# A change to a kernel

A Trainium2 kernel in raw Bass. Each change is traced through the code before it is run; then its result is given, and at the end why.

## The inputs

From the reference program:

~~~python
kernel_name = 'mk_flamingo_gated_d1_seqx_r2_d109e3'
~~~

The reference program's inputs, by name, type and shape:

~~~text
x: float32 [8, 512, 2048]
ctx_4096: float32 [8, 512, 2048]
mask_Bx1x4096_ff1: float32 [8, 1, 2048]
g_xattn: float32 [1]
g_ffn: float32 [1]
L0_xattn_Wq: float32 [256, 512]
L0_xattn_bq: float32 [256]
L0_xattn_Wk: float32 [256, 512]
L0_xattn_bk: float32 [256]
L0_xattn_Wv: float32 [256, 512]
L0_xattn_bv: float32 [256]
L0_xattn_Wo: float32 [512, 256]
L0_xattn_bo: float32 [512]
L0_ffn_W_res: float32 [16, 2048]
L0_ffn_W_pre: float32 [4, 2048]
L0_ffn_W_post: float32 [4, 2048]
L0_ffn_H_res_base: float32 [4, 4]
L0_ffn_H_pre_base: float32 [4]
L0_ffn_H_post_base: float32 [4]
L0_ffn_gate: float32 [1]
L0_ffn_W_branch: float32 [512, 512]
~~~

## The kernel

This version passes the check below. Parts that the changes do not touch are left out, as marked.

~~~python
from contextlib import ExitStack
import concourse.bass as bass
from concourse import mybir
F32 = mybir.dt.float32
BF16 = mybir.dt.bfloat16
ALU = mybir.AluOpType
ACT = mybir.ActivationFunctionType
AX = mybir.AxisListType
P = 128
B, D, S = 8, 512, 2048
W = 128
HEADS, DH = 8, 32
E = HEADS * DH
DT = D // P
ET = E // P
HPT = P // DH
CH = 4 * W
NC = S // CH
WPC = CH // W
UPC = WPC * ET
UNITS = NC * UPC
NG = B * NC
NU = B * UNITS
SCALE = float(DH) ** -0.5
NEG = -float(2 ** 40)
LN_EPS = 1e-5
RMS_EPS = 1.1920929e-07
N = 4
C = S // N
NL = 32
ITERS = 50
TAU = 0.1
SEG = 10
LG = 4
ROWS = 3 * DH
STACKED = 16 * (6 * HPT + 1)
SC = S // P
RETURNS = range(SEG, ITERS, SEG)
SMALL = 10 + 3 * len(RETURNS)
FIRST, LAST = -2 * UPC, NU + UNITS + 8
T_AT = 6
STAT_AT = 8
SELECT_AT = 11
SINK_AT = 12
SINK_PER_STEP = 3
XPRE_AT = [26, 28, 30, 32]
OUT_AT = [29, 31, 33, 35]
XS_AT = 3
XS = DT * 4
def ffn_step(g):
    f = (g - T_AT) // UNITS - 1
    return f, g - UNITS * (f + 1)
def chunk_step(g):
    return g // UPC, g % UPC
def project_at(g):
    G, r = chunk_step(g)
    made = []
    if 0 <= G + 1 < NG:
        made += {0: [("q", G + 1, 0)], 1: [("q", G + 1, 1)], 2: [("k", G + 1, 0)], 3: [("k", G + 1, 1)],
                 6: [("v", G + 1, 0)], 7: [("v", G + 1, 1)]}.get(r, [])
    if 0 <= G - 1 < NG and r in (4, 5):
        made += [("o", G - 1, 2 * (r - 4)), ("o", G - 1, 2 * (r - 4) + 1)]
    return made
def banked_at(g):
    made = project_at(g)
    if g == -1:
        made.append(("csum", 0, 0))
    f, e = ffn_step(g)
    if 0 <= f < B:
        if T_AT <= e < T_AT + SC // LG:
            made += [("t", f, LG * (e - T_AT) + j) for j in range(LG)]
        if e == SELECT_AT:
            made.append(("sel", f, 0))
        if e - 1 in XPRE_AT:
            made.append(("pre", f, XPRE_AT.index(e - 1)))
    return made
BANKED = [x for g in range(FIRST, LAST) for x in banked_at(g)]
PLACE = {x: n for n, x in enumerate(BANKED)}
ORDINAL = {}
_seen = {}
# ... lines 81 to 83 left out
def bcast(ap, axis, n):
    ap = ap.unsqueeze(axis)
    shape = list(ap.shape)
    shape[axis] = n
    return ap.broadcast_to(shape)
class Chain:
    def __init__(self, eng, sem):
        self.eng, self.sem, self.n = eng, sem, 0
    def link(self, ins):
        self.n += 1
        ins.then_inc(self.sem, 1)
        self.eng.wait_ge(self.sem, self.n)
def program(nc, x, ctx4, mask_bc, mask_t, gates, wq_t, bq, wk_t, bk, wv_t, bv, wo_t, bo, wf_t, base,
            w_branch, ident, stack_i, eye4, out):
    with ExitStack() as ctx:
        def sb(name, shape, dt=F32):
            return ctx.enter_context(nc.sbuf_tensor(name, shape, dt))
        def ps(name):
            return ctx.enter_context(nc.psum_tensor(name, [P, 512], F32))
        def sem(name):
            return ctx.enter_context(nc.semaphore(name))
# ... lines 105 to 165 left out
        pre = sb("pre", [P, DT, N])
        post = sb("post", [P, DT, N])
        ffw = sb("ffw", [P, LG + 2, 512])
        otile = ffw[:, 0:N, :]
# ... lines 170 to 176 left out
        f1 = ps("f1")
        def bank(what):
            return pool_ps[PLACE[what] % 3]
# ... lines 180 to 227 left out
        x1_added = [sem(f"x1_added{i}") for i in range(2)]
        bias_ready = sem("bias_ready")
        lg_full = sem("lg_full")
        lg_copied = sem("lg_copied")
        small_req = sem("small_req")
        small_done = sem("small_done")
        xp_first = sem("xp_first")
        xpre_ready = sem("xpre_ready")
        y_full = sem("y_full")
        coef_ready = sem("coef_ready")
        acc_ready = sem("acc_ready")
        out_ready = sem("out_ready")
        out_stored = [sem(f"out_stored{i}") for i in range(2)]
        dve_setup = sem("dve_setup")
        dve_att = sem("dve_att")
        dve_ffn = sem("dve_ffn")
        xr = x.rearrange("b (t p) s -> b p t s", p=P)
        cr = ctx4.rearrange("b (t p) s -> b p t s", p=P)
        outr = out.rearrange("b (t p) s -> b t p s", p=P)
        SMALL_LOADS = [(bq_sb[:], bq), (bk_sb[:], bk), (bv_sb[:], bv), (bo_sb[:], bo), (base_sb[:], base),
                       (id_sb[:], ident), (sti[:], stack_i), (eye_sb[:], eye4), (gate_sb[:], gates)]
        block = ctx.enter_context(nc.Block())
        def cols(G):
            return slice(G % NC * CH, (G % NC + 1) * CH)
        def o_part(G, et, m):
            both = o_sb[:, G % 2, et, :].bitcast(BF16)
            return both[:, m * CH:(m + 1) * CH]
        def place(k):
            G, r = divmod(k, UPC)
            return G, r // ET, r % ET
        def sink_steps(e):
            its = [1 + SINK_PER_STEP * (e - SINK_AT) + part for part in range(SINK_PER_STEP)]
            return [it if e >= SINK_AT and it < ITERS else None for it in its]
        @block.sync
        def _(sp):
            def load_xc(G):
                sp.dma_start(xc[:], xr[G // NC, :, :, cols(G)]).then_inc(xc_loaded, 16)
            def load_ctx(G):
                sp.dma_start(ctx_raw[:], cr[G // NC, :, :, cols(G)]).then_inc(ctx_loaded, 16)
            def load_mask(G):
                sp.dma_start(maskbc[:, G % NC, :], mask_bc[G // NC:G // NC + 1, cols(G)].broadcast_to([P, CH])
                             ).then_inc(mask_loaded[G % NC], 16)
            def load_maskt(b):
                sp.dma_start(maskt[:, b % 2, :], mask_t[b]).then_inc(maskt_loaded[b % 2], 16)
            def load_xs(b, p):
                q = XS * (b - 1) + p
                if q >= 2:
                    sp.wait_ge(xs_taken, q - 1)
                t, j = divmod(p, 4)
                sp.dma_start(xs[:, q % 2, :], xr[b, :, t, j * 512:(j + 1) * 512]).then_inc(xs_loaded[q % 2], 16)
            def stack(G, dst, blocks):
                for r, (src, part) in enumerate(blocks):
                    for h in range(HPT):
                        sp.dma_start(dst[r * DH:(r + 1) * DH, G % 2, :, h, :],
                                     src[h * DH:(h + 1) * DH, part, :, :]).then_inc(stack_loaded[G % 2], 16)
            def load_w(i, src, loaded):
                sp.dma_start(w_raw[i].rearrange("p (t e) -> p t e", t=src.shape[0] // P),
                             src.rearrange("(t p) e -> p t e", p=P)).then_inc(loaded, 16)
            def load_x0(t):
                sp.dma_start(x1[1][:, t, :], xr[0, :, t, :]).then_inc(x0_loaded[t], 16)
# ... lines 288 to 295 left out
            load_xc(0)
            for G in range(NC - 1):
                load_mask(G)
            load_maskt(0)
# ... lines 300 to 304 left out
            sp.dma_start(wb[:], w_branch.rearrange("(t p) e -> p t e", p=P)).then_inc(ffn_loaded, 16)
            for g in range(FIRST, NU):
                G, r = chunk_step(g)
                b, u = divmod(g, UNITS)
                if r == 0 and 1 <= G + 2 < NG:
                    sp.wait_ge(x_split, DT * (G + 2))
                    load_xc(G + 2)
                if g >= 0 and u < XS and b + 1 < B:
                    load_xs(b + 1, u)
                if r == 2 and 0 <= G + 1 < NG:
                    sp.wait_ge(qk_ready, 4 * (G + 1) + 2)
                    stack(G + 1, q_st, ((q_hl, 0), (q_hl, 1), (q_hl, 0)))
                if r == 4 and 0 <= G + 1 < NG:
                    sp.wait_ge(qk_ready, 4 * (G + 1) + 4)
                    stack(G + 1, k_st, ((k_hl, 0), (k_hl, 0), (k_hl, 1)))
                    sp.wait_ge(negrow_ready, G + 2)
                    sp.dma_start(k_st[ROWS:ROWS + 1, (G + 1) % 2].rearrange("p t h j -> p (t h) j"),
                                 bcast(neg_row[:], 1, HEADS)).then_inc(stack_loaded[(G + 1) % 2], 16)
                if r == 5 and 1 <= G + 2 < NG:
                    sp.wait_ge(ctx_split, G + 2)
                    load_ctx(G + 2)
                if r == 6 and NC <= G + 4 and G + 3 < NG:
                    if G > 0:
                        sp.wait_ge(wo_read, DT * G)
                    load_mask(G + 3)
                if u == UPC + 6 and g >= 0 and b + 2 < B:
                    sp.wait_ge(bias_ready, b + 1)
                    load_maskt(b + 2)
        @block.gpsimd
        def _(pool):
            def norm_x(G, t):
                if t == 0:
                    pool.wait_ge(xc_loaded, 16 * (G + 1))
                    pool.wait_ge(xstat_ready, G // NC + 1)
                nc.gpsimd.tensor_scalar(xc[:, t, :], xc[:, t, :], ra[:, 2, t:t + 1], ra[:, 4, t:t + 1],
                                        ALU.mult, ALU.add).then_inc(x_norm, 1)
            def split_x(G, t):
                pool.wait_ge(x_norm, DT * G + t + 1)
                pool.wait_ge(x_hi, DT * G + t + 1)
                nc.gpsimd.tensor_tensor(x_hl[:, 1, t, :], xc[:, t, :], x_hl[:, 0, t, :], ALU.subtract
                                        ).then_inc(x_split, 1)
            def split_ctx(G, t):
                pool.wait_ge(ctx_hi, DT * G + t + 1)
                ins = nc.gpsimd.tensor_tensor(ctx_hl[:, 1, t, :], ctx_raw[:, t, :], ctx_hl[:, 0, t, :], ALU.subtract)
                if t == DT - 1:
                    ins.then_inc(ctx_split, 1)
            def add_x(G, h):
                pool.wait_ge(wo_read, DT * G + 2 * h + 2)
                if G:
                    pool.wait_ge(x1_added[h], 16 * G)
                b = G // NC
                pool.dma_start(x1[b % 2][:, 2 * h:2 * h + 2, cols(G)], xr[b, :, 2 * h:2 * h + 2, cols(G)],
                               accum_op=ALU.add).then_inc(x1_added[h], 16)
            def store(f, t, pair):
                pool.wait_ge(out_ready, f * (2 * DT) + 2 * t + pair + 1)
                half = slice(2 * pair * C, 2 * (pair + 1) * C)
                pool.dma_start(outr[f, t, :, half], otile[:, 2 * pair:2 * pair + 2, :].rearrange("p n c -> p (n c)")
                               ).then_inc(out_stored[pair], 16)
            pool.memset(q_st[ROWS:ROWS + 1], 1.0).then_inc(zeroed, 1)
            pool.wait_ge(zeroed, 1)
            for g in range(FIRST, LAST):
                G, r = chunk_step(g)
                if 0 <= G + 2 < NG and r >= 4:
                    split_x(G + 2, r - 4)
                if 0 <= G + 2 < NG and 3 <= r < 3 + DT:
                    norm_x(G + 2, r - 3)
                if 0 <= G + 1 < NG and 1 <= r <= DT:
                    split_ctx(G + 1, r - 1)
                if 0 <= G - 1 < NG and r in (5, 6):
                    add_x(G - 1, r - 5)
                f, e = ffn_step(g)
                if 0 <= f < B:
                    for t in range(DT):
                        for pair in range(2):
                            if e == OUT_AT[t] + pair:
                                store(f, t, pair)
            for pair in range(2):
                pool.wait_ge(out_stored[pair], 16 * DT * B)
        @block.tensor
        def _(pe):
            PARTS = ((0, 0), (0, 1), (1, 0))
            def bank_free(what):
                n = PLACE[what]
                if n < 3:
                    return
                kind, c, i = BANKED[n - 3]
                if kind == "q":
                    pe.wait_ge(qk_ready, 4 * c + i + 1)
                elif kind == "k":
                    pe.wait_ge(qk_ready, 4 * c + 2 + i + 1)
                elif kind == "v":
                    pe.wait_ge(v_ready, 2 * c + i + 1)
                elif kind == "o":
                    pe.wait_ge(wo_read, DT * c + i + 1)
                elif kind == "t":
                    pe.wait_ge(t_copied, SC * c + i + 1)
                elif kind == "sel":
                    pe.wait_ge(sel_read, c + 1)
                elif kind == "pre":
                    pe.wait_ge(xt_copied, DT * c + i + 1)
                else:
                    pe.wait_ge(csum_read, 1)
            def project_x(what):
                kind, G, i = what
                w = {"q": wq, "k": wk}[kind]
                if i == 0 and kind == "q":
                    pe.wait_ge(x_split, DT * (G + 1))
                if G == 0 and i == 0:
                    pe.wait_ge(w_split, 1 if kind == "q" else 2)
                for t in range(DT):
                    for a, m in PARTS:
                        ins = nc.tensor.matmul(bank(what)[:], w[:, a, t, i * P:(i + 1) * P], x_hl[:, m, t, :],
                                               start=(t == 0 and a + m == 0), stop=(t == DT - 1 and a == 1))
                ins.then_inc(bank_full, 1)
# ... lines 419 to 432 left out
            def output(what):
                kind, G, t = what
                if t == 0:
                    pe.wait_ge(gelu_done, ET * (G + 1))
                if t == 0 and G == 0:
                    pe.wait_ge(w_split, 4)
                for et in range(ET):
                    for a, m in PARTS:
                        ins = nc.tensor.matmul(bank(what)[:], wo[:, a, et, t * P:(t + 1) * P], o_part(G, et, m),
                                               start=(et == 0 and a + m == 0), stop=(et == ET - 1 and a == 1))
                ins.then_inc(bank_full, 1)
            def sum_w(what):
                pe.wait_ge(ffn_loaded, 32)
                pe.wait_ge(consts_ready, 1)
                for k in range(SC):
                    ins = nc.tensor.matmul(bank(what)[:, 0:NL], ones[:], wf[:, k, :], start=(k == 0),
                                           stop=(k == SC - 1))
                ins.then_inc(bank_full, 1)
            def transpose_x(what):
                kind, f, k = what
                if k % LG == 0:
                    for h in range(2):
                        pe.wait_ge(x1_added[h], 16 * (NC * f + k // LG + 1))
                if f == 0 and k == 0:
                    pe.wait_ge(small_loaded, 16 * len(SMALL_LOADS))
                for t in range(DT):
                    ins = nc.tensor.transpose(bank(what)[:, t * P:(t + 1) * P], x1[f % 2][:, t, k * P:(k + 1) * P],
                                              id_sb[:])
                ins.then_inc(bank_full, 1)
            def select(what):
                kind, f, i = what
                pe.wait_ge(lg_copied, f + 1)
                for t in range(DT):
                    ins = nc.tensor.matmul(bank(what)[:, t * NL:(t + 1) * NL], lgs[:, t * P:(t + 1) * P], sti[:],
                                           start=True, stop=True)
                ins.then_inc(bank_full, 1)
            def transpose_pre(what):
                kind, f, t = what
                pe.wait_ge(xpre_ready, DT * f + t + 1)
                for j in range(C // P):
                    ins = nc.tensor.transpose(bank(what)[:, j * P:(j + 1) * P], xpre[:, j * P:(j + 1) * P], id_sb[:])
                ins.then_inc(bank_full, 1)
# ... lines 475 to 510 left out
                                     probs[:, k % 2, h * W:(h + 1) * W], start=True, stop=True)
                for h in range(HPT):
                    rows = slice(h * DH, (h + 1) * DH)
                    ins = nc.tensor.matmul(av_ps[rows, W:2 * W], ones[:, 0:DH],
                                           probs[:, k % 2, h * W:(h + 1) * W], start=True, stop=True)
                ins.then_inc(av_full, 1)
            def logits(f, n):
                pe.wait_ge(t_copied, SC * f + LG * (n + 1))
                if f and n == 0:
                    pe.wait_ge(out_ready, f * (2 * DT))
                for j in range(LG):
                    ins = nc.tensor.matmul(f1[j * NL:(j + 1) * NL, :], wf[:, LG * n + j, :], ffw[:, j, :],
                                           start=(n == 0), stop=(n == SC // LG - 1))
                ins.then_inc(lg_full, 1)
            def branch(f, t):
                pe.wait_ge(xt_copied, DT * f + t + 1)
                if t:
                    pe.wait_ge(out_ready, f * (2 * DT) + 2 * t)
                for j in range(C // P):
                    ins = nc.tensor.matmul(f1[:], xpt[:, j * P:(j + 1) * P], wb[:, j, :],
                                           start=(j == 0), stop=(j == C // P - 1))
                ins.then_inc(y_full, 1)
            for g in range(FIRST, LAST):
                if 0 <= g < NU:
                    scores(g)
                if 0 <= g - 1 < NU:
                    scores_t(g - 1)
                if 0 <= g - 2 < NU:
                    values(g - 2)
                f, e = ffn_step(g)
                if 0 <= f < B:
                    if T_AT < e <= T_AT + SC // LG:
                        logits(f, e - T_AT - 1)
                    if e in OUT_AT:
                        branch(f, OUT_AT.index(e))
                for what in banked_at(g):
                    bank_free(what)
                    if what[0] in "qk":
                        project_x(what)
                    elif what[0] == "v":
                        project_ctx(what)
                    elif what[0] == "o":
                        output(what)
                    elif what[0] == "t":
                        transpose_x(what)
                    elif what[0] == "sel":
                        select(what)
                    elif what[0] == "pre":
                        transpose_pre(what)
                    else:
                        sum_w(what)
        @block.scalar
        def _(act):
            def hi_ctx(G, t):
                if t == 0:
                    act.wait_ge(ctx_loaded, 16 * (G + 1))
                    if G:
                        act.wait_ge(bank_full, PLACE["v", G - 1, 1] + 1)
                nc.scalar.activation(ctx_hl[:, 0, t, :], ctx_raw[:, t, :], ACT.Copy).then_inc(ctx_hi, 1)
            def hi_x(G, t):
                act.wait_ge(x_norm, DT * G + t + 1)
                if t == 0 and G:
                    act.wait_ge(bank_full, PLACE["k", G - 1, 1] + 1)
                nc.scalar.activation(x_hl[:, 0, t, :], xc[:, t, :], ACT.Copy).then_inc(x_hi, 1)
            def xstat(b):
                act.wait_ge(var_ready, b + 1)
                nc.scalar.activation(ra[:, 1, :], ra[:, 0, :], ACT.Ln).then_inc(rs_act, 1)
                act.wait_ge(rs_act, 2 * b + 1)
                nc.scalar.activation(ra[:, 3, :], ra[:, 1, :], ACT.Exp, scale=-0.5).then_inc(rs_act, 1)
            def read_qk(what):
                kind, G, i = what
                act.wait_ge(bank_full, PLACE[what] + 1)
                if i == 0 and kind == "q" and G:
                    act.wait_ge(stack_loaded[(G - 1) % 2], STACKED * ((G - 1) // 2 + 1))
                dst, bias = {"q": (q_hl, bq_sb), "k": (k_hl, bk_sb)}[kind]
                nc.scalar.activation(dst[:, 0, i, :], bank(what)[:], ACT.Identity, bias=bias[:, i:i + 1]
                                     ).then_inc(qk_hi, 1)
            def read_v(what):
                kind, G, i = what
                act.wait_ge(bank_full, PLACE[what] + 1)
                if i == 0 and G >= 2:
                    act.wait_ge(av_full, UPC * (G - 1))
                nc.scalar.activation(v_t[:, G % 2, 2 * i:2 * i + 2, :].rearrange("p w e -> p (w e)"), bank(what)[:],
                                     ACT.Copy).then_inc(v_ready, 1)
            def exp_scores(k):
                b, w = divmod(k // ET, S // W)
                if k % UNITS == 0:
                    act.wait_ge(bias_ready, b + 1)
                act.wait_ge(st_full, k + 1)
                if k >= 2:
                    act.wait_ge(av_full, k - 1)
                nc.scalar.activation(probs[:, k % 2, :], st_ps[k % 2][:], ACT.Exp,
                                     bias=key_bias[:, b % 2, w:w + 1], scale=SCALE).then_inc(exp_done, 1)
            def inverse_den(k):
                act.wait_ge(av_full, k + 1)
                if k >= 2:
                    act.wait_ge(o_done, k - 1)
                nc.scalar.activation(lnden[:, k % 2, :], av_ps[:, W:2 * W], ACT.Ln).then_inc(ln_done, 1)
                act.wait_ge(ln_done, k + 1)
                nc.scalar.activation(rden[:, k % 2, :], lnden[:, k % 2, :], ACT.Exp, scale=-1.0
                                     ).then_inc(rden_done, 1)
            def gelu(G):
                nc.scalar.preload_act_table_set("gelu_and_others")
                act.wait_ge(o_done, UPC * (G + 1))
                for et in range(ET):
                    if G:
                        act.wait_ge(gelu_done, ET * (G - 1) + et + 1)
                    nc.scalar.activation(g_sb[:, et, :], o_sb[:, G % 2, et, :], ACT.Gelu,
                                         bias=bv_sb[:, et:et + 1]).then_inc(gelu_hi, 1)
                    act.wait_ge(gelu_hi, 2 * (ET * G + et) + 1)
                    nc.scalar.activation(o_part(G, et, 0), g_sb[:, et, :], ACT.Copy).then_inc(gelu_hi, 1)
                nc.scalar.preload_act_table_set("natural_log_exp_and_others")
            def copy_t(what):
                kind, f, k = what
                act.wait_ge(bank_full, PLACE[what] + 1)
                if k < LG and f:
                    for pair in range(2):
                        act.wait_ge(out_stored[pair], 16 * DT * f)
                if k >= LG and k % LG == 0:
                    act.wait_ge(lg_full, SC // LG * f + k // LG)
                nc.scalar.activation(ffw[:, k % LG, :], bank(what)[:], ACT.Copy).then_inc(t_copied, 1)
            def copy_lg(f):
                act.wait_ge(lg_full, SC // LG * (f + 1))
                nc.scalar.activation(lgs, f1[:], ACT.Copy).then_inc(lg_copied, 1)
            exp_k = (ke[:], zl[:], ACT.Exp, 1.0)
            ln_sum = (sln[:], ssum[:], ACT.Ln, 1.0)
# ... lines 637 to 643 left out
            def answer(f, start, n):
                for i in range(start, start + n):
                    dst, src, func, scale = asked[i]
                    act.wait_ge(small_req, SMALL * f + i + 1)
                    nc.scalar.activation(dst, src, func, scale=scale).then_inc(small_done, 1)
            def first_products(f, t):
                if t == 0:
                    act.wait_ge(coef_ready, 2 * f + 1)
                else:
                    act.wait_ge(bank_full, PLACE["pre", f, t - 1] + 1)
                nc.scalar.activation(xpre, x1[f % 2][:, t, 0:C], ACT.Identity, bias=rb[:, 6, t:t + 1],
                                     scale=pre[:, t, 0:1]).then_inc(xp_first, 1)
            def copy_pre(what):
                kind, f, t = what
                act.wait_ge(bank_full, PLACE[what] + 1)
                if t:
                    act.wait_ge(y_full, DT * f + t)
                nc.scalar.activation(xpt, bank(what)[:], ACT.Copy).then_inc(xt_copied, 1)
            def first_out(f, t, pair):
                if t == 0 and pair == 0:
                    act.wait_ge(coef_ready, 2 * f + 2)
                if t:
                    act.wait_ge(out_stored[pair], 16 * (DT * f + t))
                for i in range(2 * pair, 2 * pair + 2):
                    nc.scalar.activation(otile[:, i, :], x1[f % 2][:, t, 0:C], ACT.Identity, bias=ccon[:, t, i:i + 1],
                                         scale=cmat[:, t, i, 0:1]).then_inc(acc_ready, 1)
            def w_parts(i, dst, loaded):
                if i < 3:
                    act.wait_ge(loaded, 16)
                else:
                    act.wait_ge(wo_scaled, 1)
                nc.scalar.activation(dst[:, 0].rearrange("p t e -> p (t e)"), w_raw[i], ACT.Copy).then_inc(w_hi, 1)
# ... lines 676 to 683 left out
            for g in range(FIRST, LAST):
                G, r = chunk_step(g)
                b, u = divmod(g, UNITS)
                f, e = ffn_step(g)
                banked = banked_at(g)
                if 0 <= g - 1 < NU:
                    exp_scores(g - 1)
                if 0 <= g - 2 < NU:
                    inverse_den(g - 2)
                for what in banked:
                    if what[0] in "qk":
                        read_qk(what)
                    elif what[0] == "v":
                        read_v(what)
                if 0 <= G + 1 < NG and r < DT:
                    hi_ctx(G + 1, r)
                if 0 <= G + 2 < NG and r >= 4:
                    hi_x(G + 2, r - 4)
                if g == FIRST + UPC + 3:
                    w_parts(2, wv, wv_loaded)
                if g == -2:
                    w_parts(3, wo, wo_loaded)
                if 0 <= G - 1 < NG and r == 2:
                    gelu(G - 1)
                if g >= 0 and u == XS + 2 and b + 1 < B:
                    xstat(b + 1)
                if 0 <= f < B:
                    for what in banked:
                        if what[0] == "t":
                            copy_t(what)
                        elif what[0] == "pre":
                            copy_pre(what)
                    if e == T_AT + SC // LG:
                        copy_lg(f)
                    if e == STAT_AT:
                        answer(f, 0, 4)
                    if e == SELECT_AT:
                        answer(f, 4, 6)
                    for n, it in enumerate(RETURNS):
                        if it in sink_steps(e):
                            answer(f, 10 + 3 * n, 3)
                    if e + 1 in XPRE_AT:
                        first_products(f, XPRE_AT.index(e + 1))
                    for t in range(DT):
                        for pair in range(2):
                            if e + 1 == OUT_AT[t] + pair:
                                first_out(f, t, pair)
        @block.vector
        def _(dve):
# ... lines 733 to 735 left out
            def newton(chain, r, guess, value, work):
                chain.link(nc.vector.tensor_tensor(work, guess, guess, ALU.mult))
                chain.link(nc.vector.tensor_tensor(work, work, value, ALU.mult))
                chain.link(nc.vector.tensor_scalar(work, work, -0.5, 1.5, ALU.mult, ALU.add))
                chain.link(nc.vector.tensor_tensor(r, guess, work, ALU.mult))
            def stat_piece(b, p):
                q = XS * (b - 1) + p
                dve.wait_ge(xs_loaded[q % 2], 16 * (q // 2 + 1))
                nc.vector.bn_stats(bn_a[:, p // 4, p % 4, :], xs[:, q % 2, :]).then_inc(xs_taken, 1)
            def variance(b):
                if b:
                    dve.wait_ge(xs_taken, XS * b)
                nc.vector.memset(spare[:, 0:1], 0.0)
                for t in range(DT):
                    ins = nc.vector.bn_aggr(mv_a[:, t, :], bn_a[:, t].rearrange("p j s -> p (j s)"))
                ca.link(ins)
                nc.vector.tensor_scalar(ra[:, 0, :], mv_a[:, :, 1], LN_EPS, None, ALU.add).then_inc(var_ready, 1)
            def xstat(b):
                dve.wait_ge(rs_act, 2 * b + 2)
                newton(ca, ra[:, 2, :], ra[:, 3, :], ra[:, 0, :], ra[:, 1, :])
                nc.vector.scalar_tensor_tensor(out=ra[:, 4, :], in0=mv_a[:, :, 0], scalar=-1.0, in1=ra[:, 2, :],
                                               op0=ALU.mult, op1=ALU.mult).then_inc(xstat_ready, 1)
            def low_qk(what):
                kind, G, i = what
                m = 4 * G + 2 * "qk".index(kind) + i
                dve.wait_ge(qk_hi, m + 1)
                dst, bias = {"q": (q_hl, bq_sb), "k": (k_hl, bk_sb)}[kind]
                nc.vector.scalar_tensor_tensor(out=dst[:, 1, i, :], in0=bank(what)[:], scalar=bias[:, i:i + 1],
                                               in1=dst[:, 0, i, :], op0=ALU.add, op1=ALU.subtract
                                               ).then_inc(qk_ready, 1)
            def bias_row(b):
                dve.wait_ge(maskt_loaded[b % 2], 16 * (b // 2 + 1))
                nc.vector.tensor_scalar(key_bias[:, b % 2, :], maskt[:, b % 2, :], 0.0, NEG * SCALE,
                                        ALU.is_le, ALU.mult).then_inc(bias_ready, 1)
            def mask_row(G):
                dve.wait_ge(mask_loaded[G % NC], 16 * (G // NC + 1))
                if G:
                    dve.wait_ge(stack_loaded[(G - 1) % 2], STACKED * ((G - 1) // 2 + 1))
                nc.vector.tensor_scalar(neg_row[:], maskbc[0:1, G % NC, :], 0.0, NEG, ALU.is_le, ALU.mult
                                        ).then_inc(negrow_ready, 1)
            def maximum(k):
                dve.wait_ge(s_full, k + 1)
                if k >= 2:
                    dve.wait_ge(st_full, k - 1)
                nc.vector.tensor_reduce(negm[:, k % 2, :], s_ps[:].rearrange("p (h j) -> p h j", h=HPT),
                                        AX.X, ALU.max, negate=True).then_inc(max_done, 1)
            def divide(k):
                G, w, et = place(k)
                dve.wait_ge(rden_done, k + 1)
                if k % UPC == 0 and G >= 2:
                    dve.wait_ge(bank_full, PLACE["o", G - 2, DT - 1] + 1)
                nc.vector.tensor_tensor(o_sb[:, G % 2, et, w * W:(w + 1) * W], av_ps[:, 0:W], rden[:, k % 2, :],
                                        ALU.mult).then_inc(o_done, 1)
            def read_wo(what):
                kind, G, t = what
                dve.wait_ge(bank_full, PLACE[what] + 1)
                if t == 0 and G // NC >= 2 and G % NC == 0:
                    dve.wait_ge(out_ready, (G // NC - 1) * (2 * DT))
                nc.vector.scalar_tensor_tensor(out=x1[G // NC % 2][:, t, cols(G)], in0=bank(what)[:],
                                               scalar=bo_sb[:, t:t + 1], in1=maskbc[:, G % NC, :],
                                               op0=ALU.add, op1=ALU.mult).then_inc(wo_read, 1)
            def low_gelu(G, et):
                n = ET * G + et
                dve.wait_ge(gelu_hi, 2 * n + 2)
                nc.vector.tensor_tensor(o_part(G, et, 1), g_sb[:, et, :], o_part(G, et, 0), ALU.subtract
                                        ).then_inc(gelu_done, 1)
            small = [0]
            def ask(ins):
                small[0] += 1
                ins.then_inc(small_req, 1)
                dve.wait_ge(small_done, small[0])
            def stat_b(G, h):
                f, w = divmod(G, NC)
                dve.wait_ge(x1_added[h], 16 * (G + 1))
                for t in (2 * h, 2 * h + 1):
                    ins = nc.vector.bn_stats(bn_b[:, t, w, :], x1[f % 2][:, t, cols(G)])
                if w == NC - 1:
                    cf.link(ins)
# ... lines 814 to 832 left out
            def over_j(v):
                return bcast(v, 3, N)
            def over_i(v):
                return bcast(v, 2, N)
# ... lines 837 to 860 left out
            def sinkhorn_first(f):
                cf.link(nc.vector.tensor_scalar(zl[:].rearrange("p t i j -> p t (i j)"), logit[:, :, 0:N * N],
                                                1.0 / TAU, None, ALU.mult))
                for z, e in ((zl[:], ke[:]), (zcol, kcol)):
                    cf.link(nc.vector.tensor_reduce(m_t, z, AX.X, ALU.max))
                    ask(nc.vector.tensor_tensor(z, z, bcast(m_t, 3, N), ALU.subtract))
                    ask(nc.vector.tensor_reduce(s_t, e, AX.X, ALU.add))
                    less = nc.vector.tensor_tensor(z, z, bcast(l_t, 3, N), ALU.subtract)
                    if e is kcol:
                        ask(less)
                    else:
                        cf.link(less)
            def sinkhorn(f, it):
                kpc = kp[:].rearrange("p t i j -> p t j i")
                if it % SEG == 1:
                    cf.link(nc.vector.tensor_reduce(s_t, ke[:], AX.X, ALU.add))
                else:
                    cf.link(nc.vector.tensor_tensor(kp[:], ke[:], over_i(sv[:]), ALU.mult))
                    cf.link(nc.vector.tensor_reduce(s_t, kp[:], AX.X, ALU.add))
                cf.link(nc.vector.reciprocal(sa[:], s_t))
                cf.link(nc.vector.tensor_tensor(kp[:], ke[:], over_j(sa[:]), ALU.mult))
                cf.link(nc.vector.tensor_reduce(s_t, kpc, AX.X, ALU.add))
                made = nc.vector.reciprocal(sv[:], s_t)
                if it not in RETURNS:
                    cf.link(made)
                else:
                    ask(made)
                    ask(nc.vector.tensor_tensor(zl[:], zl[:], over_i(l_t), ALU.add))
                    ask(nc.vector.tensor_tensor(zl[:], zl[:], over_j(l_t), ALU.add))
                if it == ITERS - 1:
                    coefficients(f)
            def coefficients(f):
# ... lines 893 to 895 left out
                cf.link(nc.vector.tensor_scalar(flat, flat, gt[:, 2:3], None, ALU.mult))
                cf.link(nc.vector.tensor_tensor(flat, flat, bcast(eye_g[:], 1, DT), ALU.add))
                cf.link(nc.vector.tensor_scalar(flat, flat, gt[:, 1:2], None, ALU.mult))
                cf.link(nc.vector.tensor_reduce(s_t, kp[:], AX.X, ALU.add))
                cf.link(nc.vector.tensor_tensor(ccon[:], s_t, bcast(rb[:, 6, :], 2, N), ALU.mult))
                cf.link(nc.vector.tensor_tensor(flat, flat, bcast(rb[:, 3, :], 2, N * N), ALU.mult))
                nc.vector.tensor_tensor(cmat[:].rearrange("p t i j -> p t (i j)"), flat, bcast(eye_sb[:], 1, DT),
                                        ALU.add).then_inc(coef_ready, 1)
                dve.wait_ge(coef_ready, 2 * f + 2)
            def make_xpre(f, t):
                dve.wait_ge(xp_first, DT * f + t + 1)
                for n in range(1, N):
                    ins = nc.vector.scalar_tensor_tensor(out=xpre, in0=x1[f % 2][:, t, n * C:(n + 1) * C],
                                                         scalar=pre[:, t, n:n + 1], in1=xpre,
                                                         op0=ALU.mult, op1=ALU.add)
                    if n < N - 1:
                        cf.link(ins)
                ins.then_inc(xpre_ready, 1)
            def make_out(f, t, pair):
                streams = range(2 * pair, 2 * pair + 2)
                for j in range(1, N):
                    for i in streams:
                        if j == 1:
                            dve.wait_ge(acc_ready, f * (DT * N) + t * N + i + 1)
                        ins = nc.vector.scalar_tensor_tensor(out=otile[:, i, :], in0=x1[f % 2][:, t, j * C:(j + 1) * C],
                                                             scalar=cmat[:, t, i, j:j + 1], in1=otile[:, i, :],
                                                             op0=ALU.mult, op1=ALU.add)
                    cf.link(ins)
                if pair == 0:
                    dve.wait_ge(y_full, DT * f + t + 1)
                for i in streams:
                    ins = nc.vector.scalar_tensor_tensor(out=otile[:, i, :], in0=f1[:], scalar=post[:, t, i:i + 1],
                                                         in1=otile[:, i, :], op0=ALU.mult, op1=ALU.add)
                ins.then_inc(out_ready, 1)
            def low_w(i, dst):
                dve.wait_ge(w_hi, i + 1)
                nc.vector.tensor_tensor(dst[:, 1].rearrange("p t e -> p (t e)"), w_raw[i],
                                        dst[:, 0].rearrange("p t e -> p (t e)"), ALU.subtract).then_inc(w_split, 1)
            nc.vector.memset(ones[:], 1.0).then_inc(consts_ready, 1)
            for t in range(DT):
                dve.wait_ge(x0_loaded[t], 16)
                for j in range(4):
# ... lines 938 to 945 left out
            dve.wait_ge(gates_act, 2)
            cs.link(nc.vector.tensor_scalar(gt[:, 5:6], gt[:, 4:5], 1.0, None, ALU.add))
            cs.link(nc.vector.reciprocal(gt[:, 2:3], gt[:, 5:6]))
            cs.link(nc.vector.tensor_scalar(gt[:, 3:4], gt[:, 2:3], -1.0, 1.0, ALU.mult, ALU.add))
            cs.link(nc.vector.tensor_scalar(eye_g[:], eye_sb[:], gt[:, 3:4], None, ALU.mult))
            cs.link(nc.vector.tensor_scalar(bo_sb[:], bo_sb[:], gt[:, 0:1], None, ALU.mult))
            for g in range(FIRST, LAST):
                G, r = chunk_step(g)
                b, u = divmod(g, UNITS)
                f, e = ffn_step(g)
                its = sink_steps(e) if 0 <= f < B else [None] * SINK_PER_STEP
                banked = banked_at(g)
                if 0 <= g < NU:
                    maximum(g)
                if its[0] is not None:
                    sinkhorn(f, its[0])
                if 0 <= g - 2 < NU:
                    divide(g - 2)
                if its[1] is not None:
                    sinkhorn(f, its[1])
                for what in banked:
                    if what[0] in "qk":
                        low_qk(what)
                    elif what[0] == "o":
                        read_wo(what)
                if r == 0 and 0 <= G + 1 < NG and (G + 1) % NC == 0:
                    bias_row((G + 1) // NC)
                if r == 3 and 0 <= G + 1 < NG:
                    mask_row(G + 1)
                if 0 <= G - 1 < NG and r in (2, 3):
                    low_gelu(G - 1, r - 2)
                if 0 <= G - 1 < NG and r == 7:
                    stat_b(G - 1, 0)
                if 0 <= G - 2 < NG and r == 0:
                    stat_b(G - 2, 1)
                if g >= 0 and 2 <= u < XS + 2 and b + 1 < B:
                    stat_piece(b + 1, u - 2)
                if g >= 0 and u == XS + 1 and b + 1 < B:
                    variance(b + 1)
                if g >= 0 and u == XS + 2 and b + 1 < B:
                    xstat(b + 1)
                if g == FIRST + UPC + 3:
                    low_w(2, wv)
                if g == -3:
# ... lines 990 to 997 left out
                if 0 <= f < B:
                    if e == STAT_AT:
                        stat_finish(f)
                    if e == SELECT_AT:
# ... lines 1002 to 1012 left out
_OUTS = [((B, D, S), "float32")]
def kernel(x, ctx_4096, mask_Bx1x4096_ff1, g_xattn, g_ffn, L0_xattn_Wq, L0_xattn_bq, L0_xattn_Wk, L0_xattn_bk,
# ... lines 1015 to 1020 left out
    A = np.asarray
    def rows(v):
        return np.broadcast_to(A(v).reshape(1, -1), (P, A(v).size))
    mask = A(mask_Bx1x4096_ff1)[:, 0, :]
    pad = np.zeros((NL - N * N - 2 * N, S), np.float32)
    ordered = [
# ... lines 1027 to 1033 left out
        A(L0_ffn_W_branch), np.eye(P, dtype=np.float32), np.tile(np.eye(NL, dtype=np.float32), (4, 1)),
        rows(np.eye(N, dtype=np.float32)),
# ... lines 1036 to 1038 left out
    for i, a in enumerate(ordered):
        a = np.ascontiguousarray(a)
        arrays[f"in_{i}_dram"] = a
        args.append(nc.dram_tensor(f"in_{i}_dram", a.shape, _mybir.dt.from_np(a.dtype), kind="ExternalInput").ap())
    for i, (shape, dtype) in enumerate(_OUTS):
        dt = _mybir.dt.from_np(np.dtype(dtype))
        args.append(nc.dram_tensor(f"out_{i}_dram", shape, dt, kind="ExternalOutput").ap())
# ... lines 1046 to 1049 left out
~~~

## The check

Each version is built for the chip and then run in the instruction-level simulator with its race detector on. The run must end, and the outputs must be finite and agree with the reference within bounds. A version can fail by a data race, a semaphore race, a deadlock, NaN or inf, wrong values, a read of memory that it has not written, or a refusal by the build. The simulator fills memory that was never written with NaN and refuses most reads of bytes that still belong to an earlier tile.

## Change 1, to the kernel above

~~~diff
--- before.py
+++ after.py
@@ -39,7 +39,7 @@
 SMALL = 10 + 3 * len(RETURNS)
 FIRST, LAST = -2 * UPC, NU + UNITS + 8
 T_AT = 6
-STAT_AT = 8
+STAT_AT = 9
 SELECT_AT = 11
 SINK_AT = 12
 SINK_PER_STEP = 3
@@ -234,6 +234,7 @@
         xp_first = sem("xp_first")
         xpre_ready = sem("xpre_ready")
         y_full = sem("y_full")
+        y_read = sem("y_read")
         coef_ready = sem("coef_ready")
         acc_ready = sem("acc_ready")
         out_ready = sem("out_ready")
@@ -311,19 +312,19 @@
                     load_xc(G + 2)
                 if g >= 0 and u < XS and b + 1 < B:
                     load_xs(b + 1, u)
-                if r == 2 and 0 <= G + 1 < NG:
+                if r == 3 and 0 <= G + 1 < NG:
                     sp.wait_ge(qk_ready, 4 * (G + 1) + 2)
                     stack(G + 1, q_st, ((q_hl, 0), (q_hl, 1), (q_hl, 0)))
-                if r == 4 and 0 <= G + 1 < NG:
+                if r == 5 and 0 <= G + 1 < NG:
                     sp.wait_ge(qk_ready, 4 * (G + 1) + 4)
                     stack(G + 1, k_st, ((k_hl, 0), (k_hl, 0), (k_hl, 1)))
                     sp.wait_ge(negrow_ready, G + 2)
                     sp.dma_start(k_st[ROWS:ROWS + 1, (G + 1) % 2].rearrange("p t h j -> p (t h) j"),
                                  bcast(neg_row[:], 1, HEADS)).then_inc(stack_loaded[(G + 1) % 2], 16)
-                if r == 5 and 1 <= G + 2 < NG:
+                if r == 6 and 1 <= G + 2 < NG:
                     sp.wait_ge(ctx_split, G + 2)
                     load_ctx(G + 2)
-                if r == 6 and NC <= G + 4 and G + 3 < NG:
+                if r == 7 and NC <= G + 4 and G + 3 < NG:
                     if G > 0:
                         sp.wait_ge(wo_read, DT * G)
                     load_mask(G + 3)
@@ -370,8 +371,8 @@
                     norm_x(G + 2, r - 3)
                 if 0 <= G + 1 < NG and 1 <= r <= DT:
                     split_ctx(G + 1, r - 1)
-                if 0 <= G - 1 < NG and r in (5, 6):
-                    add_x(G - 1, r - 5)
+                if 0 <= G - 1 < NG and r in (6, 7):
+                    add_x(G - 1, r - 6)
                 f, e = ffn_step(g)
                 if 0 <= f < B:
                     for t in range(DT):
@@ -517,7 +518,7 @@
             def logits(f, n):
                 pe.wait_ge(t_copied, SC * f + LG * (n + 1))
                 if f and n == 0:
-                    pe.wait_ge(out_ready, f * (2 * DT))
+                    pe.wait_ge(y_read, DT * f)
                 for j in range(LG):
                     ins = nc.tensor.matmul(f1[j * NL:(j + 1) * NL, :], wf[:, LG * n + j, :], ffw[:, j, :],
                                            start=(n == 0), stop=(n == SC // LG - 1))
@@ -525,7 +526,7 @@
             def branch(f, t):
                 pe.wait_ge(xt_copied, DT * f + t + 1)
                 if t:
-                    pe.wait_ge(out_ready, f * (2 * DT) + 2 * t)
+                    pe.wait_ge(y_read, DT * f + t)
                 for j in range(C // P):
                     ins = nc.tensor.matmul(f1[:], xpt[:, j * P:(j + 1) * P], wb[:, j, :],
                                            start=(j == 0), stop=(j == C // P - 1))
@@ -541,8 +542,6 @@
                 if 0 <= f < B:
                     if T_AT < e <= T_AT + SC // LG:
                         logits(f, e - T_AT - 1)
-                    if e in OUT_AT:
-                        branch(f, OUT_AT.index(e))
                 for what in banked_at(g):
                     bank_free(what)
                     if what[0] in "qk":
@@ -559,6 +558,8 @@
                         transpose_pre(what)
                     else:
                         sum_w(what)
+                if 0 <= f < B and e in OUT_AT:
+                    branch(f, OUT_AT.index(e))
         @block.scalar
         def _(act):
             def hi_ctx(G, t):
@@ -913,19 +914,27 @@
                 ins.then_inc(xpre_ready, 1)
             def make_out(f, t, pair):
                 streams = range(2 * pair, 2 * pair + 2)
+                if pair:
+                    for i in streams:
+                        dve.wait_ge(acc_ready, f * (DT * N) + t * N + i + 1)
+                        ins = nc.vector.scalar_tensor_tensor(out=otile[:, i, :], in0=f1[:], scalar=post[:, t, i:i + 1],
+                                                             in1=otile[:, i, :], op0=ALU.mult, op1=ALU.add)
+                    ins.then_inc(y_read, 1)
+                    dve.wait_ge(y_read, DT * f + t + 1)
                 for j in range(1, N):
                     for i in streams:
-                        if j == 1:
+                        if j == 1 and pair == 0:
                             dve.wait_ge(acc_ready, f * (DT * N) + t * N + i + 1)
                         ins = nc.vector.scalar_tensor_tensor(out=otile[:, i, :], in0=x1[f % 2][:, t, j * C:(j + 1) * C],
                                                              scalar=cmat[:, t, i, j:j + 1], in1=otile[:, i, :],
                                                              op0=ALU.mult, op1=ALU.add)
-                    cf.link(ins)
+                    if j < N - 1 or pair == 0:
+                        cf.link(ins)
                 if pair == 0:
                     dve.wait_ge(y_full, DT * f + t + 1)
-                for i in streams:
-                    ins = nc.vector.scalar_tensor_tensor(out=otile[:, i, :], in0=f1[:], scalar=post[:, t, i:i + 1],
-                                                         in1=otile[:, i, :], op0=ALU.mult, op1=ALU.add)
+                    for i in streams:
+                        ins = nc.vector.scalar_tensor_tensor(out=otile[:, i, :], in0=f1[:], scalar=post[:, t, i:i + 1],
+                                                             in1=otile[:, i, :], op0=ALU.mult, op1=ALU.add)
                 ins.then_inc(out_ready, 1)
             def low_w(i, dst):
                 dve.wait_ge(w_hi, i + 1)
@@ -954,30 +963,27 @@
                 b, u = divmod(g, UNITS)
                 f, e = ffn_step(g)
                 its = sink_steps(e) if 0 <= f < B else [None] * SINK_PER_STEP
-                banked = banked_at(g)
                 if 0 <= g < NU:
                     maximum(g)
                 if its[0] is not None:
                     sinkhorn(f, its[0])
+                for what in banked_at(g - 1):
+                    if what[0] in "qk":
+                        low_qk(what)
+                    elif what[0] == "o":
+                        read_wo(what)
                 if 0 <= g - 2 < NU:
                     divide(g - 2)
                 if its[1] is not None:
                     sinkhorn(f, its[1])
-                for what in banked:
-                    if what[0] in "qk":
-                        low_qk(what)
-                    elif what[0] == "o":
-                        read_wo(what)
                 if r == 0 and 0 <= G + 1 < NG and (G + 1) % NC == 0:
                     bias_row((G + 1) // NC)
-                if r == 3 and 0 <= G + 1 < NG:
+                if r == 4 and 0 <= G + 1 < NG:
                     mask_row(G + 1)
                 if 0 <= G - 1 < NG and r in (2, 3):
                     low_gelu(G - 1, r - 2)
-                if 0 <= G - 1 < NG and r == 7:
-                    stat_b(G - 1, 0)
-                if 0 <= G - 2 < NG and r == 0:
-                    stat_b(G - 2, 1)
+                if 0 <= G - 2 < NG and r in (0, 1):
+                    stat_b(G - 2, r)
                 if g >= 0 and 2 <= u < XS + 2 and b + 1 < B:
                     stat_piece(b + 1, u - 2)
                 if g >= 0 and u == XS + 1 and b + 1 < B:
~~~

### Trace

1. The hunks, in order.
- `STAT_AT` goes from 8 to 9, for both ACT `answer(f, 0, 4)` and DVE `stat_finish`.
- New semaphore `y_read`.
- SP: q_st stacking moves from r 2 to 3, k_st plus neg_row from 4 to 5, `load_ctx` from 5 to 6, `load_mask` from 6 to 7.
- Pool: `add_x` moves from r 5, 6 to 6, 7.
- PE: `logits` and `branch` wait on `y_read` instead of `out_ready` before overwriting PSUM f1; `branch` now comes after the banked work of its step.
- DVE `make_out`: pair 1 adds f1 first, increments `y_read`, then adds the x1 terms; its last x1 term is unlinked and carries `out_ready`.
- DVE main loop: `low_qk` and `read_wo` take `banked_at(g - 1)` and sit after `maximum(g)` and `its[0]`; `mask_row` moves to r 4; `stat_b` moves to r 0 and 1 of two chunks later.

2. Constants: CH = 512, NC = 4, WPC = 4, ET = 2, so UPC = 8, UNITS = 32, NG = 32, NU = 256, SC = 16, LG = 4. For sample f, g = e + 32(f + 1), so r = e mod 8.

3. Is f1 released too early? `y_read` rises once per (f, t), on the last f1 read of pair 1. Pair 0's f1 reads stand earlier on the DVE queue, which the Trainium skill's PSUM page calls strict FIFO. `branch(f, t)` waits for DT*f + t, meaning t - 1 has been read; `logits(f, 0)` waits for 4f, all four reads of the previous sample. The counts match, and pair 1 inherits pair 0's `y_full` wait.

4. Does pair 1 read a stale otile? Streams 2 and 3 each wait `acc_ready`, add f1, and then `dve.wait_ge(y_read, DT * f + t + 1)` stands before the j = 1 read. j = 1 and j = 2 are linked; j = 3 carries `out_ready`, which `store` and the later `read_wo` wait for. For pair 0 all three j are linked before f1 is added. The semaphore wait answers the Vector page's warning about a same-engine read after write.

5. SP and Pool shifts. `mask_row(G + 1)` at r 4 feeds `negrow_ready`, which SP awaits at r 5. `load_mask(G + 3)` overwrites slot (G - 1) % 4 after wo_read reaches 4G, which includes all four reads of chunk G - 1. `add_x` still waits `wo_read`, DT*G + 2h + 2. The moves change only program position; those waits travel with them.

6. Statistics. `stat_b(G - 2, 0)` and `(G - 2, 1)` run at r 0 and 1. Chunk 3 is therefore finished at G = 5, r = 1, g = 41, e = 9. The `stat_b` call stands above the `if 0 <= f < B` block, so it precedes `stat_finish` at e = 9. The body of `stat_finish` is left out; the position fits.

7. PE's branch move. At e = 29 (r = 5) the banked list is o2, o3, pre1, and then branch 0. `copy_pre(1)` waits y_full for branch 0, on ACT, after its bank is full. Would pre1's `bank_free` need that copy? Its predecessor three places back is o1 of e = 28, read by DVE in step 29 after `maximum`, and `scores` of that step is already issued. No cycle arises there.

8. The delayed DVE reads against the three-bank rotation. `bank_free(what)` makes item n wait for the consumer of item n - 3. Before the change DVE read a q bank in step g itself. Now it reads it in step g + 1, after `maximum(g + 1)`, whose first line is `dve.wait_ge(s_full, k + 1)`. Question: can PE in step g wait for the reader of a bank filled in that same step? That takes four or more banked items, with a q, k or o at least three places before another.

9. Count the steps carrying transposes, e = 6 to 9:
- e = 6 (r = 6): v0, t0, t1, t2, t3. t2 waits for v0, read by ACT `read_v` in the same step; t3 waits for t0, also ACT. These are not delayed.
- e = 7 (r = 7): v1, t4 to t7, the same shape.
- e = 8 (r = 0): q0, t8, t9, t10, t11. t10 is three places after q0.
- e = 9 (r = 1): q1, t12 to t15, the same shape as e = 8.

10. The first trip at e = 8 is f = 0, g = 40, G = 5. `project_at(40)` gives ("q", 6, 0), and `banked_at` then appends t8 to t11. PE issues `scores(40)`, `scores_t(39)`, `values(38)`, `logits(0, 1)`, q(6,0), t8 and t9. Before t10 it runs `pe.wait_ge(qk_ready, 4 * 6 + 0 + 1)`, which is 25.

11. Who raises `qk_ready` to 25? The printed incrementer is `low_qk`, once per q or k item, with m = 4G + ...; chunks 0 to 5 give 24. The 25th is `low_qk(("q", 6, 0))`, reached in DVE step 41 from `banked_at(40)`. Ahead of it stands `maximum(41)`, since 0 <= 41 < 256, waiting for s_full >= 42. The body of `scores` is left out, but the main loop calls it once per g, and `maximum(k)` needs count k + 1. The 42nd count belongs to `scores(41)`, which PE issues in step 41, after all banked work of step 40.

12. So PE in step 40 waits for qk_ready 25, DVE in step 41 waits for s_full 42, and each stands ahead of the other's increment on an in-order stream. Could ACT or DMA break it? ACT's `read_qk` raises only `qk_hi`; ACT then blocks in `copy_t` of t10 on `bank_full`. SP and Pool raise neither semaphore. The old order closed this: step 40's DVE `low_qk` followed `maximum(40)`, whose s_full 41 PE had already supplied.

13. Does something fail earlier? Before g = 38 a step has at most two banked items: q, k, v or two o, with csum beside v1 at g = -1. For g < 0 no `maximum` gates the reads. A two-item step reaches back only to earlier steps, whose DVE reads sit in step g or before, behind an s_full that PE has already issued. No unordered access was found in the moved loads and adds up to step 40.

14. Forecast: the cycle between PE's t10 and DVE's `maximum(41)` does not depend on timing and is met at g = 40, before any `make_out` runs. The f1 and otile rewrite looks sound but is never reached. The version is expected to hang.

Verdict before the run: it deadlocks (chance of passing: 3 in 100).

### Result

The version deadlocked.

~~~text
DeadlockException: Deadlock detected!
simulate(): machine quiescent with 32 timeline(s) still parked — deadlock:
  core 0 I-15165: parked on SemWait { wait: SyncWait { sync_type: semaphore, id: 140, ant_name: Some("bank_full"), wait_mode: sem_ge_imm, wait_value: Some(65), wait_reg: None }, receive_overhead_ns: 8 }
  core 0 I-1592: parked on SemWait { wait: SyncWait { sync_type: semaphore, id: 127, ant_name: Some("ctx_hi"), wait_mode: sem_ge_imm, wait_value: Some(26), wait_reg: None }, receive_overhead_ns: 35 }
  core 0 I-19462: parked on SemWait { wait: SyncWait { sync_type: semaphore, id: 147, ant_name: Some("s_full"), wait_mode: sem_ge_imm, wait_value: Some(42), wait_reg: None }, receive_overhead_ns: 11 }
  core 0 I-332: parked on SemWait { wait: SyncWait { sync_type: semaphore, id: 112, ant_name: Some("xs_taken"), wait_mode: sem_ge_imm, wait_value: Some(24), wait_reg: None }, receive_overhead_ns: 0 }
  core 0 I-4392: parked on SemWait { wait: SyncWait { sync_type: semaphore, id: 133, ant_name: Some("qk_ready"), wait_mode: sem_ge_imm, wait_value: Some(25), wait_reg: None }, receive_overhead_ns: 29 }
[cut]
~~~

## Trying a fix

Steps 8 to 12 find it. `qk_ready` 25 is PE before t10, `s_full` 42 is DVE in `maximum(41)`, and `bank_full` 65 is ACT in `copy_t` of t10, place 64. With the banked items in this order, the read of q(6,0) must precede `maximum(41)`; q(6,1) before t14 is the same slip.

~~~diff
--- before.py
+++ after.py
@@ -968,5 +968,6 @@
                 if its[0] is not None:
                     sinkhorn(f, its[0])
-                for what in banked_at(g - 1):
+                late, now = banked_at(g - 1), banked_at(g)
+                for what in (late if len(late) <= 3 else []) + (now if len(now) > 3 else []):
                     if what[0] in "qk":
                         low_qk(what)
~~~

Only steps with more than three items are read at once, after a `maximum` whose scores PE has issued; all others stay delayed. At e = 9 the read also precedes `stat_finish`, which likely asks ACT for `answer`, standing after `copy_t`. Each item is read once, and the order of q and k holds. The risk is the hitherto unreached `make_out` rewrite and the left-out lines; its counts look consistent. Chance of passing: 86 in 100.

The patched version passed the check.

The run confirms that reading q(6,0) and q(6,1) in their own steps ends the deadlock; no chip ran it. This cures the fault and gives up the one-step delay for q reads at e = 8 and 9. Moving the late loop ahead of `maximum` would free t10, but at e = 9 would likely leave `stat_finish` waiting on ACT's `answer`, behind `copy_t`. The `stat_finish` forecast rests on left-out lines.

## Why change 1 failed

The deciding rule is `bank_free`: item n waits for the reader of item n - 3. That reader must therefore not stand behind a wait that PE feeds only after item n; here that is in its next step. The original list held the same items, but DVE read `banked` in step 40 after `maximum(40)`, already supplied. The rule comes from the code's waits and program order. A chip would hang too (not run): the Trainium skill's page on debugging hangs lists unsatisfiable semaphore waits as a cause.

The trace in hindsight. The forecast of a hang was right. Steps 10 to 12 decided it and hold. Recounting places t10 at 64, so `copy_t` needs `bank_full` 65, which supports step 12's claim that ACT blocks there. Step 11 rested on the left-out body of `scores`; the parked `s_full` wait supports its reading. Step 6 rested on the left-out `stat_finish`, and steps 3 and 4 covered f1 and otile; the first run stopped before all of these. The patched version keeps those lines and passes, which agrees with the three steps without testing any hunk alone.

To carry over. When a consumer's read of a rotating PSUM bank is moved one step later, list the banked items of every step and check that none waits, as many places back as there are banks, for a read now standing behind a wait that the producer feeds only after that item.
